# A change to a kernel

A Trainium2 kernel in raw Bass. Each change is traced through the code before it is run; then its result is given, and at the end why.

## The inputs

From the reference program:

~~~python
kernel_name = 'mk_xattn_ffn_d2_seqx_r4_72b4b3'
~~~

The reference program's inputs, by name, type and shape:

~~~text
x: float32 [8, 256, 256]
ctx_1024: float32 [8, 256, 256]
fside_Bx16xSxS2_0: float32 [8, 16, 256, 256]
mask_Bx1xSxS2_ik1: int32 [8, 1, 256, 256]
L0_xattn_W: float32 [256, 256]
L0_xattn_b: float32 [256]
L0_ffn_weight: float32 [256, 256]
L1_xattn_Wq: float32 [256, 256]
L1_xattn_Wk: float32 [256, 256]
L1_xattn_Wv: float32 [256, 256]
L1_xattn_Wo: float32 [256, 256]
L1_xattn_W1: float32 [1024, 256]
L1_xattn_b1: float32 [1024]
L1_xattn_W2: float32 [256, 1024]
L1_xattn_b2: float32 [256]
L1_xattn_g1: float32 [256]
L1_xattn_be1: float32 [256]
L1_xattn_g2: float32 [256]
L1_xattn_be2: float32 [256]
L1_ffn_Wr: float32 [256, 8]
L1_ffn_W1: float32 [8, 256, 1024]
L1_ffn_b1: float32 [8, 1024]
L1_ffn_W2: float32 [8, 1024, 256]
L1_ffn_b2: float32 [8, 256]
~~~

## The kernel

This version passes the check below. Parts that the changes do not touch are left out, as marked.

~~~python
from contextlib import ExitStack
from collections import namedtuple
import numpy as np
import concourse.bass as bass
from concourse import mybir
ALU = mybir.AluOpType
ACT = mybir.ActivationFunctionType
AX_X = mybir.AxisListType.X
F32 = mybir.dt.float32
F32R = mybir.dt.float32r
BF16 = mybir.dt.bfloat16
I32 = mybir.dt.int32
U32 = mybir.dt.uint32
P = 128
NB, SEQ, D = 8, 256, 256
H, DK = 16, 16
QT = SEQ // P
DC = D // P
FF = 1024
FC = FF // P
NTILE = NB * QT
E = 8
CAP = max(4, -(-NB * SEQ * 2 // E))
ST = CAP // P
EPS = 1e-5
MASKED = -1e30
ROUND = 12582912.0
NBITS = 30
DIGIT = 3
ROUNDS = NBITS // DIGIT
CANDS = 2 ** DIGIT
A, C = "A", "C"
BATCHES = range(NB)
class Quad(namedtuple("Quad", "kind b w")):
    @property
    def c(self):
        return self.w // 2
    @property
    def par(self):
        return self.w % 2
def timetable():
    grid = {}
    for b in BATCHES:
        for w in range(4):
            grid[8 * (b - 1) + (w if b < 2 else 2 * w)] = Quad(A, b, w)
            grid[8 * (b + 1) + (1 + w if b > NB - 3 else 1 + 2 * w)] = Quad(C, b, w)
    return grid
GRID = timetable()
FIRST, LAST = -16, 8 * (NB + 3)
ORDER = [GRID[pos] for pos in sorted(GRID)]
PLACE = {q: pos for pos, q in GRID.items()}
NUMBER = {q: n for n, q in enumerate(ORDER)}
C_ORDER = [q for q in ORDER if q.kind == C]
C_NUMBER = {q: n for n, q in enumerate(C_ORDER)}
MAX_TILE = {(q, half): (2 * [p for p in ORDER if p.par == q.par].index(q) + half) % 3 for q in ORDER for half in range(2)}
CHUNKS = [(q.kind, q.b, q.c) for q in ORDER if q.par == 1]
CHUNK_NO = {k: n for n, k in enumerate(CHUNKS)}
BEFORE_PROBS = [0 if n < 4 else CHUNK_NO[ORDER[n - 4].kind, ORDER[n - 4].b, ORDER[n - 4].c] + 1 for n in range(len(ORDER))]
def values_place(kind, b, c):
    return PLACE[Quad(kind, b, 2 * c + 1)] + 1
def values_step(kind, b, c):
    return 2 * values_place(kind, b, c) + 1
def normalised_by(step):
    return sum(values_step(*k) <= step for k in CHUNKS)
def jobs_before(step, first):
    return sum(16 * b + first < step for b in BATCHES)
def wait(eng, sem, value):
    if value > 0:
        eng.wait_ge(sem, value)
def build(nc, a, out):
    with ExitStack() as ctx:
        def sb(name, shape, dt=F32):
            return ctx.enter_context(nc.sbuf_tensor(name, shape, dt))
        def psum(name, shape=(P, 512), dt=F32):
            return ctx.enter_context(nc.psum_tensor(name, list(shape), dt))
        def sem(name):
            return ctx.enter_context(nc.semaphore(name))
        normed_dram = nc.dram_tensor("normed_dram", [NB * SEQ, D], F32).ap()
# ... lines 79 to 90 left out
        ident = sb("ident", [P, P])
        ident_b = sb("ident_b", [P, P], BF16)
        half_neg = sb("half_neg", [P, QT])
        st6 = {k: sb(f"st6_{k}", [P, QT, 6]) for k in "ABCFGR"}
# ... lines 95 to 106 left out
        def lay(name, shape, dt=F32):
            return layer_memory.enter_context(nc.sbuf_tensor(name, shape, dt))
# ... lines 109 to 113 left out
        probs = lay("probs", [P, 4, 4, QT, SEQ])
        row_max = [[lay(f"row_max_{par}{n}", [P, QT, P]) for n in range(3)] for par in range(2)]
        mask_int = lay("mask_int", [P, 2, QT * SEQ], I32)
        mask_bf = lay("mask_bf", [P, 2, 2, QT * SEQ], BF16)
# ... lines 118 to 140 left out
        with ExitStack() as start_memory:
            def start(name, shape):
                return start_memory.enter_context(nc.sbuf_tensor(name, shape, F32))
# ... lines 144 to 162 left out
        kept = sb("kept", [P, CANDS, E])
        count = sb("count", [P, E])
        flag = sb("flag", [P, NTILE, CANDS - 1, E], BF16)
        above = sb("above", [P, NTILE, E], BF16)
# ... lines 167 to 195 left out
        ps_m = [psum(f"ps_m{i}") for i in range(2)]
# ... lines 197 to 213 left out
        S = {n: sem(n) for n in (
            "const_b", "const_done", "wb_step", "wb_T", "wb_copied", "mask_ready", "x_biased",
            "qa_T", "q_ready_a", "wa_out", "x1_ready", "hb_T", "hb_T_copied", "had_out", "q_step", "q_capped",
            "q_int_ready", "q_int_T", "q_int_T_copied", "tern_out", "yq_ready", "x2_ready",
# ... lines 218 to 225 left out
        def chunk_number(kind, b, c):
            return CHUNK_NO[kind, b, c]
        def quad_of(pos):
            return GRID.get(pos)
        def number(quad):
            return NUMBER[quad]
        def half_number(quad, half):
            return 2 * NUMBER[quad] + half
        def group(quad, half):
            return (PLACE[quad] - 1 + half) % 2
        def previous_half(step):
            pos, half = divmod(step - 1, 2)
            return quad_of(pos + 1), half
        def upto(b):
            return min(max(b + 1, 0), NB)
        def pe_transposes(bank, src, idn, last_sem):
            for c in range(DC):
                for t in range(QT):
                    ins = nc.tensor.matmul(bank[:, (c * QT + t) * P:(c * QT + t + 1) * P],
                                           src[:, t, c * P:(c + 1) * P], idn[:, :],
                                           start=True, stop=True, is_transpose=True)
            ins.then_inc(last_sem, 1)
        def pe_token_major(bank, actT, weight, last_sem):
            for t in range(QT):
                for c in range(DC):
                    ins = nc.tensor.matmul(bank[:, t * D:(t + 1) * D], actT[:, c, t * P:(t + 1) * P],
                                           weight[:, c, :], start=(c == 0), stop=(c == DC - 1))
            ins.then_inc(last_sem, 1)
        def pe_feature_major(bank, actT, weight, last_sem):
            for o in range(DC):
                for c in range(DC):
                    ins = nc.tensor.matmul(bank[:, o * SEQ:(o + 1) * SEQ], weight[:, c, o * P:(o + 1) * P],
                                           actT[:, c, :], start=(c == 0), stop=(c == DC - 1))
            ins.then_inc(last_sem, 1)
        def queries(q):
            return q_op[q.kind][q.b % 2][:, q.c, q.par, :]
        def keys(q):
            return (k_op_a if q.kind == A else k_op_c[q.b % 2])[:, q.c, q.par, :]
        def pe_wait_maximum(pe, q, half):
            wait(pe, max_taken, half_number(q, half))
            if half == 0:
                if q.w == 0:
                    pe.wait_ge(S["q_ready_a"] if q.kind == A else S["q_ready_c"], q.b + 1)
                    if q.kind == C:
                        pe.wait_ge(S["k_ready"], q.b + 1)
                if q.kind == A:
                    pe.wait_ge(ld[f"k_a{q.w}"], 16 * (q.b + 1))
                    pe.wait_ge(S["mask_ready"], q.b + 1)
        def pe_maximum_scores(q, j, qt):
            r = slice(32 * j, 32 * j + 32)
            return nc.tensor.matmul(row_scores[:, j % 2, qt * SEQ:(qt + 1) * SEQ], queries(q)[r, qt * P:(qt + 1) * P],
                                    keys(q)[r, :], start=(q.kind == C and qt == 0), stop=(qt == QT - 1))
        def pe_wait_scores(pe, q, half):
            n = number(q)
            if half == 0:
                before = ORDER[n - 1] if n else None
            else:
                before = q
            if before is not None and before.kind == A:
                pe.wait_ge(exp_done, 2 * number(before) + 2 - half)
            elif before is not None:
                pe.wait_ge(bias_added, 2 * C_NUMBER[before] + 2 - half)
        def pe_scores(q, j, kb):
            r = slice(32 * j, 32 * j + 32)
            return nc.tensor.matmul(key_scores[:, j % 2, kb * SEQ:(kb + 1) * SEQ], keys(q)[r, kb * P:(kb + 1) * P],
                                    queries(q)[r, :], start=(q.kind == C and kb == 0), stop=(kb == QT - 1))
        def pe_mask(bank, q, way):
            nc.tensor.matmul(bank, ident_b[:, :], mask_bf[:, q.b % 2, way, :], start=True, stop=False)
        def pe_round(pe, now, then, half):
            if then is not None:
                pe_wait_maximum(pe, then, half)
                if then.kind == A:
                    for n in range(2):
                        pe_mask(row_scores[:, n, :], then, 0)
            if now is not None:
                pe_wait_scores(pe, now, half)
                if now.kind == A:
                    for n in range(2):
                        pe_mask(key_scores[:, n, :], now, 1)
                pe.wait_ge(max_added, half_number(now, half) + 1)
            for t in range(QT):
                if then is not None:
                    for j in heads_of(group(then, half)):
                        ins_then = pe_maximum_scores(then, j, t)
                if now is not None:
                    for j in heads_of(group(now, half)):
                        ins_now = pe_scores(now, j, t)
            if then is not None:
                ins_then.then_inc(max_scores, 1)
            if now is not None:
                ins_now.then_inc(scores_ready, 1)
        def pe_maximum_rows(pe, q, half):
            n = half_number(q, half)
            pe.wait_ge(max_taken, n + 1)
            wait(pe, max_added, n)
            for qt in range(QT):
                ins = nc.tensor.matmul(ps_r[:, qt * P:(qt + 1) * P], row_max[q.par][MAX_TILE[q, half]][:, qt, :], ident[:, :],
                                       start=True, stop=True, is_transpose=True)
            ins.then_inc(max_rows, 1)
        def pe_values(pe, q):
            last = number(q)
            first = NUMBER[Quad(q.kind, q.b, q.w - 1)]
            bank, v = ps_v, v_op[q.kind]
            step = values_step(q.kind, q.b, q.c)
            pe.wait_ge(exp_done, 2 * last + 2)
            wait(pe, norm_done, chunk_number(q.kind, q.b, q.c))
            if q.kind == A:
                pe.wait_ge(ld["v_a"], 16 * (q.b + 1))
            else:
                pe.wait_ge(S["v_ready"], q.b + 1)
            wait(pe, S["x1_ready"], jobs_before(step, 2))
            wait(pe, S["y_ready"], jobs_before(step, 36))
            wait(pe, S["gelu_done"], jobs_before(step, 42) + jobs_before(step, 45))
            for what in ("values", "sums"):
                col = 0 if what == "values" else SEQ
                for par in range(2):
                    for kb in range(QT):
                        for j in range(4):
                            f = q.c * P + 32 * j
                            left = v[:, par, kb, f:f + 32] if what == "values" else ones_op[:, par, :]
                            ins = nc.tensor.matmul(bank[32 * j:32 * j + 32, col:col + SEQ], left,
                                                   probs[:, (first, last)[par] % 4, j, kb, :],
                                                   start=(par == 0 and kb == 0), stop=(par == 1 and kb == 1))
            ins.then_inc(pv_done, 1)
        def pe_f1(pe, f, n):
            bank = ps_m[1] if n % 2 == 0 else ps_v
            for hc in (2 * n, 2 * n + 1):
                for c in range(DC):
                    ins = nc.tensor.matmul(bank[:, (hc % 2) * SEQ:(hc % 2 + 1) * SEQ],
                                           w_1[:, c, hc * P:(hc + 1) * P], zT[:, c, :],
                                           start=(c == 0), stop=(c == DC - 1))
            ins.then_inc(S["f1_out"], 1)
        def pe_f2(pe, f, quarter):
            t, half = divmod(quarter, 2)
            for hc in range(half * FC // 2, (half + 1) * FC // 2):
                ins = nc.tensor.matmul(ps_m[1][:, t * D:(t + 1) * D], hidT[:, hc, t * P:(t + 1) * P],
                                       w_2[:, hc, :], start=(hc == 0), stop=(hc == FC - 1))
            if quarter == 3:
                ins.then_inc(S["f2_out"], 1)
        def pe_side(pe, i, s):
            p, r, v, f, o = i + 2, i, i - 1, i - 2, i - 3
            step = 16 * i + s
            if s in (0, 3, 5) and o in BATCHES:
                pe_f2(pe, o, {0: 1, 3: 2, 5: 3}[s])
            if s == 2 and r in BATCHES:
                wait(pe, S["gelu_done"], 2 * jobs_before(step, 45))
                wait(pe, S["y_ready"], jobs_before(step, 36))
                pe.wait_ge(norm_done, normalised_by(step))
                if r == 0:
                    pe.wait_ge(ld["w"], 16 * N_WEIGHTS)
                pe_token_major(ps_v, attnT[A], w_a, S["wa_out"])
            if s == 2 and p in BATCHES:
                pe.wait_ge(ln_done["A"], p + 1)
                wait(pe, S["q_ready_a"], p)
                wait(pe, S["q_ready_c"], upto(i - 1))
                if p >= 2:
                    pe.wait_ge(S["wb_copied"], 2)
                pe_transposes(ps_m[0], nrm["A"], ident, S["qa_T"])
            if s == 3 and i == -1:
                pe_start(pe)
            if s == 3 and v in BATCHES:
                pe.wait_ge(S["q_ready_a"], upto(p))
                pe.wait_ge(S["q_ready_c"], v + 1)
                pe_token_major(ps_m[0], ctxT_c, w_v, S["v_out"])
            if s == 4 and r in BATCHES:
                pe.wait_ge(ln_done["B"], r + 1)
                pe.wait_ge(S["q_ready_a"], upto(p))
                wait(pe, S["v_ready"], upto(v))
                pe_transposes(ps_m[0], nrm["B"], ident, S["hb_T"])
            if s == 4 and f in BATCHES:
                wait(pe, S["x1_ready"], jobs_before(step, 2))
                pe.wait_ge(norm_done, normalised_by(step))
                wait(pe, S["gelu_done"], 2 * jobs_before(step, 45))
                pe_token_major(ps_v, attnT[C], w_o, S["wo_out"])
            if s == 5 and r in BATCHES:
                pe.wait_ge(S["hb_T_copied"], r + 1)
                pe_token_major(ps_m[0], hbT, had, S["had_out"])
            if s == 7 and f in BATCHES:
                pe.wait_ge(ln_done["F"], f + 1)
                wait(pe, S["yf_ready"], f)
                pe_transposes(ps_m[1], nrm["F"], ident, S["z_T"])
            if s == 7 and r in BATCHES:
                pe.wait_ge(S["q_int_ready"], r + 1)
                for c in range(DC):
                    for t in range(QT):
                        ins = nc.tensor.matmul(ps_m0_bf16(c * QT + t), q_int[:, t, c * P:(c + 1) * P],
                                               ident_b[:, :], start=True, stop=True, is_transpose=True)
                ins.then_inc(S["q_int_T"], 1)
            if s == 8 and r in BATCHES:
                pe.wait_ge(S["q_int_T_copied"], r + 1)
                pe_token_major(ps_m[0], q_intT, w_b_ternT, S["tern_out"])
            if s == 8 and f in BATCHES:
                pe.wait_ge(S["z_T_copied"], f + 1)
                pe_f1(pe, f, 0)
            if s == 10 and f in BATCHES:
                wait(pe, norm_done, normalised_by(step))
                pe.wait_ge(S["y_ready"], f + 1)
                wait(pe, S["x1_ready"], jobs_before(step, 2))
                pe_f1(pe, f, 1)
            if s == 10 and r in BATCHES:
                pe.wait_ge(ld["ctxT_c"], 16 * (r + 1))
                pe.wait_ge(S["yq_ready"], r + 1)
                pe_feature_major(ps_m[0], ctxT_c, w_k, S["k_out"])
            if s == 11 and o in BATCHES:
                pe.wait_ge(ln_done["R"], o + 1)
                wait(pe, S["k_ready"], upto(r))
                wait(pe, S["v_ready"], upto(v))
                wait(pe, S["logit_ready"], o)
                pe_transposes(ps_m[0], nrm["R"], ident, S["xr_T"])
            if s == 12 and o in BATCHES:
                pe.wait_ge(S["xr_T_copied"], o + 1)
                for t in range(QT):
                    for c in range(DC):
                        ins = nc.tensor.matmul(ps_m[0][:, t * E:(t + 1) * E], xrT[:, c, t * P:(t + 1) * P],
                                               w_r[:, c, :], start=(c == 0), stop=(c == DC - 1))
                ins.then_inc(S["logit_out"], 1)
            if s == 12 and f in BATCHES:
                pe.wait_ge(S["gelu_done"], 2 * f + 1)
                pe_f1(pe, f, 2)
            if s == 13 and r in BATCHES:
                pe.wait_ge(ln_done["C"], r + 1)
                pe.wait_ge(S["k_ready"], r + 1)
                wait(pe, S["logit_ready"], upto(o))
                pe_transposes(ps_m[0], nrm_c[r % 2], ident, S["xc_T"])
            if s == 13 and f in BATCHES:
                wait(pe, norm_done, normalised_by(step))
                pe_f1(pe, f, 3)
            if s == 14 and r in BATCHES:
                pe.wait_ge(S["xc_T_copied"], r + 1)
                pe_feature_major(ps_m[0], xcT, w_q, S["q_out"])
            if s == 14 and f in BATCHES:
                pe.wait_ge(S["gelu_done"], 2 * f + 2)
                pe_f2(pe, f, 0)
        def ps_m0_bf16(i):
            return ps_m[0][:, 0:256].bitcast(BF16)[:, i * P:(i + 1) * P]
        def pe_layers(pe):
            for step in range(2 * FIRST, 2 * LAST):
                pos, half = divmod(step, 2)
                now, then, past = quad_of(pos), quad_of(pos + 1), quad_of(pos - 1)
                maximised, of_half = previous_half(step)
                if now is not None or then is not None:
                    pe_round(pe, now, then, half)
                if maximised is not None:
                    pe_maximum_rows(pe, maximised, of_half)
                if half == 1 and past is not None and past.par == 1:
                    pe_values(pe, past)
                pe_side(pe, *divmod(step, 16))
        def ve_take_maximum(ve, q, half):
            n = number(q)
            ve.wait_ge(max_scores, 2 * n + half + 1)
            first = DK * (1 - q.par)
            g = group(q, half)
            of = row_max[q.par][MAX_TILE[q, half]][:, :, :].rearrange("p t (j r) -> p j t r", j=4)[:, 2 * g:2 * g + 2, :, first]
            if q.kind == A:
                nc.vector.tensor_reduce(of, row_scores[:, :, :].rearrange("p j (t k) -> p j t k", t=QT), AX_X, ALU.max
                                        ).then_inc(max_taken, 1)
                return
            m = C_NUMBER[q]
            ve.wait_ge(ld[f"bias_q{m % 2}"], 16 * (m // 2 + 1))
            for j in range(2):
                for qt in range(QT):
                    ins = nc.vector.tensor_tensor_reduce(
                        row_scores[:, j, qt * SEQ:(qt + 1) * SEQ], row_scores[:, j, qt * SEQ:(qt + 1) * SEQ], bias_q[:, m % 2, 2 * g + j, qt, :],
                        1.0, -3.0e38, ALU.add, ALU.max, of[:, j, qt:qt + 1])
            ins.then_inc(max_taken, 1)
        def ve_add_maximum(ve, q, half):
            g = group(q, half)
            r = slice(64 * g, 64 * g + 64)
            ve.wait_ge(max_rows, half_number(q, half) + 1)
            nc.vector.tensor_tensor(queries(q)[r, :], ps_r[r, 0:SEQ], queries(q)[r, :], ALU.add).then_inc(max_added, 1)
        def heads_of(g):
            return range(2 * g, 2 * g + 2)
        def heads(q, half):
            return slice(2 * group(q, half), 2 * group(q, half) + 2)
        def ve_add_bias(ve, q, half):
            n, m = number(q), C_NUMBER[q]
            ve.wait_ge(scores_ready, 2 * n + half + 1)
            if half == 0:
                ve.wait_ge(ld[f"bias_k{m % 2}"], 16 * (m // 2 + 1))
                wait(ve, pv_done, BEFORE_PROBS[n])
            nc.vector.tensor_tensor(probs[:, n % 4, heads(q, half), :, :].rearrange("p j t q -> p j (t q)"), key_scores[:, :, :],
                                    bias_k[:, m % 2, heads(q, half), :, :].rearrange("p j t q -> p j (t q)"),
                                    ALU.add).then_inc(bias_added, 1)
        def ve_normalise(ve, q):
            n = chunk_number(q.kind, q.b, q.c)
            ve.wait_ge(pv_done, n + 1)
            if q.c == 0:
                wait(ve, S["wa_out"] if q.kind == A else S["wo_out"], q.b)
            nc.vector.reciprocal(attnT[q.kind][:, q.c, :], ps_v[:, SEQ:2 * SEQ]).then_inc(inv_ready, 1)
            ve.wait_ge(inv_ready, n + 1)
            nc.vector.tensor_tensor(attnT[q.kind][:, q.c, :], ps_v[:, 0:SEQ], attnT[q.kind][:, q.c, :],
                                    ALU.mult).then_inc(norm_done, 1)
        def ve_ln_stats(ve, k, b, src):
            for t in range(QT):
                ins = nc.vector.bn_stats(st6[k][:, t, :], src(t))
            ins.then_inc(ln_bn[k], 1)
            ve.wait_ge(ln_bn[k], b + 1)
            for t in range(QT):
                ins = nc.vector.bn_aggr(mv[k][:, t, :], st6[k][:, t, :])
            ins.then_inc(ln_stats[k], 1)
        def ve_ln_apply(ve, k, b, dst, src):
            ve.wait_ge(ln_rstd[k], b + 1)
            for t in range(QT):
                ins = nc.vector.tensor_scalar(dst[:, t, :], src(t), mv[k][:, t, 0:1], rstd[k][:, t:t + 1],
                                              ALU.subtract, ALU.mult)
            ins.then_inc(ln_done[k], 1)
        def xtile(b):
            return lambda t: x_all[:, 2 * b + t, :]
        def xpair(b):
            return x_all[:, 2 * b:2 * b + 2, :]
        def ve_side(ve, i, s):
            p, r, f, o = i + 2, i, i - 2, i - 3
            if s == 0 and p in BATCHES:
                ve.wait_ge(ld["x0" if p == 0 else "x1" if p == 1 else "x"], 16)
                ve_ln_stats(ve, "A", p, xtile(p))
            if s == 1 and p in BATCHES:
                wait(ve, S["qa_T"], p)
                wait(ve, S["z_T"], p - 4)
                ve_ln_apply(ve, "A", p, nrm["A"], xtile(p))
            if s == 4 and i == -2:
                ve_start(ve)
            if s == 2 and r in BATCHES:
                ve.wait_ge(S["wa_out"], r + 1)
                ve.wait_ge(S["x_biased"], r + 1)
                nc.vector.tensor_tensor(xpair(r), ps_v[:, :].rearrange("p (t d) -> p t d", t=QT),
                                        xpair(r), ALU.add).then_inc(S["x1_ready"], 1)
                ve.wait_ge(S["x1_ready"], r + 1)
                ve_ln_stats(ve, "B", r, xtile(r))
            if s == 3 and r in BATCHES:
                wait(ve, S["hb_T"], r)
                wait(ve, S["x3_ready"], r - 3)
                ve_ln_apply(ve, "B", r, nrm["B"], xtile(r))
            if s == 4 and f in BATCHES:
                ve.wait_ge(S["wo_out"], f + 1)
                wait(ve, ln_done["G"], f - 1)
                nc.vector.tensor_tensor(y_attn[f % 2][:, :, :], ps_v[:, :].rearrange("p (t d) -> p t d", t=QT),
                                        nrm_c[f % 2][:, :, :], ALU.add).then_inc(S["y_ready"], 1)
                ve.wait_ge(S["y_ready"], f + 1)
                ve_ln_stats(ve, "F", f, lambda t: y_attn[f % 2][:, t, :])
            if s == 5 and f in BATCHES:
                wait(ve, S["z_T"], f)
                wait(ve, S["qa_T"], min(p + 1, NB))
                ve_ln_apply(ve, "F", f, nrm["F"], lambda t: y_attn[f % 2][:, t, :])
            if s == 6 and o in BATCHES:
                ve.wait_ge(S["f2_out"], o + 1)
                ve.wait_ge(S["yb_ready"], o + 1)
                nc.vector.tensor_tensor(y_attn[o % 2][:, :, :], ps_m[1][:, :].rearrange("p (t d) -> p t d", t=QT),
                                        y_attn[o % 2][:, :, :], ALU.add).then_inc(S["yf_ready"], 1)
                ve.wait_ge(S["yf_ready"], o + 1)
                ve_ln_stats(ve, "G", o, lambda t: y_attn[o % 2][:, t, :])
            if s == 5 and r in BATCHES:
                ve.wait_ge(S["had_out"], r + 1)
                nc.vector.tensor_reduce(q_amax[:, :], ps_m[0][:, :].rearrange("p (t d) -> p t d", t=QT), AX_X,
                                        ALU.max, apply_absolute_value=True).then_inc(S["q_step"], 1)
                ve.wait_ge(S["q_step"], r * 4 + 1)
                nc.vector.tensor_scalar(q_scale[:, :], q_amax[:, :], 1e-5, 1.0 / 7.0,
                                        ALU.max, ALU.mult).then_inc(S["q_step"], 1)
                ve.wait_ge(S["q_step"], r * 4 + 2)
                nc.vector.reciprocal(q_inv[:, :], q_scale[:, :]).then_inc(S["q_step"], 1)
                ve.wait_ge(S["q_step"], r * 4 + 3)
                wait(ve, S["x2_ready"], r)
                for t in range(QT):
                    ins = nc.vector.tensor_scalar(q_rnd[:, t, :], ps_m[0][:, t * D:(t + 1) * D], q_inv[:, t:t + 1],
                                                  ROUND, ALU.mult, ALU.add)
                ins.then_inc(S["q_step"], 1)
            if s == 6 and r in BATCHES:
                ve.wait_ge(S["q_step"], r * 4 + 4)
                nc.vector.tensor_scalar(q_rnd[:, :, :], q_rnd[:, :, :], -ROUND, 7.0,
                                        ALU.add, ALU.min).then_inc(S["q_capped"], 1)
                ve.wait_ge(S["q_capped"], r + 1)
                wait(ve, S["q_int_T"], r)
                nc.vector.tensor_scalar(q_int[:, :, :], q_rnd[:, :, :], -8.0, None,
                                        ALU.max).then_inc(S["q_int_ready"], 1)
            if s == 7 and o in BATCHES:
                wait(ve, S["x3_ready"], o)
                wait(ve, S["hb_T"], min(r + 1, NB))
                ve_ln_apply(ve, "G", o, nrm["G"], lambda t: y_attn[o % 2][:, t, :])
            if s == 9 and o in BATCHES:
                ve.wait_ge(S["x3_ready"], o + 1)
                ve_ln_stats(ve, "R", o, xtile(o))
            if s == 8 and r in BATCHES:
                ve.wait_ge(S["tern_out"], r + 1)
                for t in range(QT):
                    ins = nc.vector.scalar_tensor_tensor(q_rnd[:, t, :], ps_m[0][:, t * D:(t + 1) * D],
                                                         q_scale[:, t:t + 1], w_b_row[:, :], ALU.mult, ALU.mult)
                ins.then_inc(S["yq_ready"], 1)
            if s == 10 and o in BATCHES:
                wait(ve, S["xr_T"], o)
                wait(ve, S["stored_n"], 16 * o)
                ve_ln_apply(ve, "R", o, nrm["R"], xtile(o))
            if s == 10 and r in BATCHES:
                ve.wait_ge(S["x2_ready"], r + 1)
                ve_ln_stats(ve, "C", r, xtile(r))
            if s == 12 and o in BATCHES:
                ve.wait_ge(S["logit_out"], o + 1)
                nc.vector.tensor_copy(logits[:, 2 * o:2 * o + 2, :],
                                      ps_m[0][:, 0:QT * E].rearrange("p (t e) -> p t e", t=QT)
                                      ).then_inc(S["logit_ready"], 1)
            if s == 11 and r in BATCHES:
                wait(ve, S["y_ready"], r - 1)
                ve_ln_apply(ve, "C", r, nrm_c[r % 2], xtile(r))
        def ve_layers(ve):
            for step in range(2 * FIRST, 2 * LAST):
                pos, half = divmod(step, 2)
                now, then, past = quad_of(pos), quad_of(pos + 1), quad_of(pos - 1)
                maximised, of_half = previous_half(step)
                if then is not None:
                    ve_take_maximum(ve, then, half)
                if now is not None and now.kind == C:
                    ve_add_bias(ve, now, half)
                if maximised is not None:
                    ve_add_maximum(ve, maximised, of_half)
                ve_side(ve, *divmod(step, 16))
                if half == 1 and past is not None and past.par == 1:
                    ve_normalise(ve, past)
        def ac_exponentials(ac, q, half):
            n = number(q)
            of = probs[:, n % 4, heads(q, half), :, :].rearrange("p j t q -> p j (t q)")
            if q.kind == A:
                ac.wait_ge(scores_ready, 2 * n + half + 1)
                wait(ac, pv_done, BEFORE_PROBS[n])
                nc.scalar.activation(of, key_scores[:, :, :], ACT.Exp).then_inc(exp_done, 1)
            else:
                ac.wait_ge(bias_added, 2 * C_NUMBER[q] + half + 1)
                nc.scalar.activation(of, of, ACT.Exp).then_inc(exp_done, 1)
        def ac_queries(ac, kind, b, bank, ready):
            dst = q_op[kind][b % 2]
            for par in range(2):
                ins = nc.scalar.activation(dst[:, :, par, :], bank[:, :].rearrange("p (c q) -> p c q", c=DC), ACT.Copy,
                                           scale=sides[:, par:par + 1])
            ins.then_inc(ready, 1)
        def flat(tile):
            return tile[:, :, :].rearrange("p c q -> p (c q)")
        def ac_gelu(ac, f, n):
            for hc in range(4 * n, 4 * n + 4):
                bank = ps_m[1] if hc // 2 % 2 == 0 else ps_v
                ins = nc.scalar.activation(hidT[:, hc, :], bank[:, (hc % 2) * SEQ:(hc % 2 + 1) * SEQ],
                                           ACT.Gelu, bias=cols[:, 2 * DC + hc:2 * DC + hc + 1])
            ins.then_inc(S["gelu_done"], 1)
        def ac_side(ac, i, s):
            p, r, v, f, o = i + 2, i, i - 1, i - 2, i - 3
            if s == 3 and i == -1:
                ac_start(ac)
            if s == 2 and p in BATCHES:
                ac.wait_ge(S["qa_T"], p + 1)
                ac_queries(ac, A, p, ps_m[0], S["q_ready_a"])
            if s == 3 and v in BATCHES:
                ac.wait_ge(S["v_out"], v + 1)
# ... lines 674 to 716 left out
        def ac_layers(ac):
            for pos in range(FIRST, LAST):
                i, k = divmod(pos, 8)
                now = quad_of(pos)
                for half in range(2):
                    if now is not None:
                        ac_exponentials(ac, now, half)
                    ac_side(ac, i, 2 * k + half)
        def po_rstd(po, k, b):
            po.wait_ge(ln_stats[k], b + 1)
            nc.gpsimd.tensor_scalar(var_eps[k][:, :], mv[k][:, :, 1], EPS, None, ALU.add).then_inc(ln_eps[k], 1)
            po.wait_ge(ln_eps[k], b + 1)
            nc.gpsimd.tensor_tensor(rstd[k][:, :], var_eps[k][:, :], half_neg[:, :], ALU.pow).then_inc(ln_rstd[k], 1)
        def po_masks(po, p):
            po.wait_ge(ld["mask"], 16 * (p + 1))
            if p >= 2:
                po.wait_ge(scores_ready, 2 * NUMBER[Quad(A, p - 2, 3)] + 2)
            nc.gpsimd.tensor_scalar(mask_bf[:, p % 2, :, :], mask_int[:, :, :], 0, MASKED,
                                    ALU.is_equal, ALU.mult).then_inc(S["mask_ready"], 1)
# ... lines 736 to 775 left out
        def po_layers(po):
            for pos in range(FIRST, LAST):
                i, k = divmod(pos, 8)
                po_side(po, i, 2 * k)
                po_side(po, i, 2 * k + 1)
        def ve_constants(ve):
            nc.vector.tensor_copy(ident_b[:, :], ident[:, :]).then_inc(S["const_b"], 1)
        N_START = 11
        def ve_start(ve):
            done = [0]
            def step(ins):
                ins.then_inc(S["wb_step"], 1)
                done[0] += 1
                ve.wait_ge(S["wb_step"], done[0])
            ve.wait_ge(ld["w_b"], 16)
            step(nc.vector.tensor_reduce(w_b_abs[:, :], w_b[:, :, :], AX_X, ALU.add, apply_absolute_value=True))
            step(nc.vector.tensor_scalar(w_b_scale[:, :], w_b_abs[:, :], 1.0 / D, 1e-5, ALU.mult, ALU.max))
            step(nc.vector.tensor_scalar(w_b_half[:, :, 0], w_b_scale[:, :], 0.5, None, ALU.mult))
# ... lines 794 to 800 left out
        def pe_start(pe):
            pe.wait_ge(S["wb_step"], N_START)
            pe.wait_ge(S["q_ready_a"], 2)
            pe_transposes(ps_m[0], w_b_tern, ident, S["wb_T"])
            for c in range(DC):
                ins = nc.tensor.matmul(ps_m[1][:, c * P:(c + 1) * P], w_b_bc[:, c, :], ident[:, :],
                                       start=True, stop=True)
            ins.then_inc(S["wb_T"], 1)
        def ac_start(ac):
            ac.wait_ge(S["wb_T"], 2)
            nc.scalar.copy(flat(w_b_ternT), ps_m[0][:, :]).then_inc(S["wb_copied"], 1)
            nc.scalar.copy(w_b_row[:, :], ps_m[1][:, 0:D]).then_inc(S["wb_copied"], 1)
        def po_start(po):
            nc.gpsimd.memset(half_neg[:, :], -0.5).then_inc(S["const_done"], 1)
            for par in range(2):
                for n in range(3):
                    nc.gpsimd.memset(row_max[par][n][:, :, :], 0.0).then_inc(S["const_done"], 1)
            nc.gpsimd.memset(v_op[C][:, :, :, :], 0.0).then_inc(S["const_done"], 1)
            po.wait_ge(S["const_done"], 8)
# ... lines 820 to 822 left out
        def tok(ap):
            return ap[:, :, :].rearrange("p t e -> p (t e)")
        def every_tile(ap):
            return ap[:, :, :].to_broadcast([P, NTILE, E])
        def every_expert(ap):
            return ap[:, :, :].to_broadcast([P, NTILE, E])
        N_ROUTE = 5 + 6
        def ve_route(ve):
            done = [0]
            def step(ins):
                ins.then_inc(S["rt_step"], 1)
                done[0] += 1
                ve.wait_ge(S["rt_step"], done[0])
# ... lines 836 to 855 left out
        def ac_route(ac):
            ac.wait_ge(S["rt_step"], 2)
            nc.scalar.activation(rt_exp[:, :, :], rt_shift[:, :, :], ACT.Exp).then_inc(S["rt_exp"], 1)
# ... lines 859 to 884 left out
        def pe_threshold(pe):
            pe.wait_ge(S["rt_step"], N_ROUTE - 1)
            with pe.Fori(0, ROUNDS) as n:
                for t in range(NTILE):
                    if t % (NTILE // 2) == 0:
                        pe.wait_ge(S["flag_ready"], n * 2 + 1 + t // (NTILE // 2))
                    ins = nc.tensor.matmul(ps_m[0][:, 0:(CANDS - 1) * E], ones_b[:, :],
                                           flag[:, t, :, :].rearrange("p k e -> p (k e)"),
                                           start=(t == 0), stop=(t == NTILE - 1))
                ins.then_inc(S["rank_count"], 1)
        def pe_ranks(flags, last_sem):
            nc.tensor.matmul(ps_m[1][:, 0:P], upper_b[:, :], tok(flags), start=True, stop=False)
            for t in range(NTILE - 1):
                rest = NTILE - 1 - t
                ins = nc.tensor.matmul(ps_m[1][:, (t + 1) * E:P].rearrange("p (t e) -> p t e", e=E), ones_b[:, :],
                                       flags[:, t:t + 1, :].to_broadcast([P, rest, E]),
                                       start=False, stop=(rest == 1))
            ins.then_inc(last_sem, 1)
        def ve_slots(ve):
            n0 = 4 * ROUNDS
            done = [n0]
            def step(ins):
                ins.then_inc(S["rank_step"], 1)
                done[0] += 1
                ve.wait_ge(S["rank_step"], done[0])
            step(nc.vector.tensor_tensor(above[:, :, :], score[:, :, :], every_tile(cur), ALU.is_gt))
            step(nc.vector.tensor_tensor(equal[:, :, :], score[:, :, :], every_tile(cur), ALU.is_equal))
            ve.wait_ge(S["sel_out"], 2)
            step(nc.vector.tensor_reduce(count[:, :], ps_m[0][:, 0:P].rearrange("p (t e) -> p e t", t=NTILE),
                                         AX_X, ALU.add))
            step(nc.vector.tensor_scalar(room[:, 0, :], count[:, :], -1.0, float(CAP), ALU.mult, ALU.add))
            step(nc.vector.tensor_tensor(early[:, :, :], ps_m[1][:, 0:P].rearrange("p (t e) -> p t e", e=E),
                                         every_tile(room), ALU.is_lt))
# ... lines 918 to 936 left out
        def pe_slots(pe):
            n0 = 4 * ROUNDS
            pe.wait_ge(S["rank_step"], n0 + 2)
            nc.tensor.matmul(ps_m[0][:, 0:P], ones_b[:, :], tok(above), start=True, stop=True).then_inc(S["sel_out"], 1)
            pe_ranks(equal, S["sel_out"])
            pe.wait_ge(S["rank_step"], n0 + 7)
            pe_ranks(chosen, S["slot_out"])
        def ve_onehot(ve, e):
            wait(ve, S["comp_out"], e)
            nc.vector.tensor_tensor(block_info[:, :, :, :],
                                    in_block[:, :, bass.ds(e, 1), :].rearrange("p t o s -> p t (o s)")
                                    .rearrange("p t (s o) -> p t s o", o=1).to_broadcast([P, NTILE, ST, 5]),
                                    info[:, :, bass.ds(e, 1), :].to_broadcast([P, NTILE, ST, 5]), ALU.mult)
            nc.vector.tensor_tensor(onehot[:, :, :], place[:, :, bass.ds(e, 1)].to_broadcast([P, NTILE, P]),
                                    moe_f32[:, 2 * P:3 * P].rearrange("p (o s) -> p o s", o=1).to_broadcast([P, NTILE, P]),
                                    ALU.is_equal).then_inc(S["onehot_ready"], 1)
        def ve_slot_tokens(ve, e):
            ve.wait_ge(S["comp_out"], e + 1)
            nc.vector.tensor_copy(comp[:, :, :], ps_c[:, 0:ST * 5].rearrange("p (s c) -> p s c", c=5)
                                  ).then_inc(S["comp_copied"], 1)
            ve.wait_ge(S["comp_copied"], e + 1)
            wait(ve, S["scattered"], (e - 3) * 16 * ST)
            nc.vector.scalar_tensor_tensor(idx[e % 4][:, :], comp[:, :, 0], float(P), comp[:, :, 1],
                                           ALU.mult, ALU.add).then_inc(S["idx_ready"], 1)
            nc.vector.tensor_tensor(gate1[:, :], comp[:, :, 2], comp[:, :, 3], ALU.add).then_inc(S["gate_step"], 1)
            ve.wait_ge(S["gate_step"], e + 1)
            nc.vector.tensor_tensor(gate[e % 4][:, :], gate1[:, :], comp[:, :, 4], ALU.add).then_inc(S["gate_ready"], 1)
        def ve_split_tokens(ve, e):
            ve.wait_ge(S["xT_hi"], e + 1)
            for c in range(DC):
                ins = nc.vector.tensor_tensor(xT_l[:, c, :], ps_m[c][:, :], xT_h[:, c, :].bitcast(F32), ALU.subtract)
            ins.then_inc(S["xT_ready"], 1)
        def ve_first(ve):
            ve_onehot(ve, 0)
            ve_slot_tokens(ve, 0)
            ve_onehot(ve, 1)
            ve_slot_tokens(ve, 1)
            ve_onehot(ve, 2)
            ve_split_tokens(ve, 0)
# ... lines 976 to 996 left out
        def ve_low_w2(ve, e, n):
            ve.wait_ge(S["w2_hi"], 4 * e + n + 1)
            nc.vector.tensor_tensor(w2_l[:, 2 * n:2 * n + 2, :], w2e[:, 2 * n:2 * n + 2, :],
                                    w2_h[:, 2 * n:2 * n + 2, :].bitcast(F32), ALU.subtract).then_inc(S["w2_lo"], 1)
        def pe_compact(pe, e):
            pe.wait_ge(S["onehot_ready"], e + 1)
            wait(pe, S["comp_copied"], e)
            for t in range(NTILE):
                ins = nc.tensor.matmul(ps_c[:, 0:ST * 5], onehot[:, t, :],
                                       block_info[:, t, :, :].rearrange("p s c -> p (s c)"),
                                       start=(t == 0), stop=(t == NTILE - 1))
            ins.then_inc(S["comp_out"], 1)
        def pe_gathered(pe, e):
            pe.wait_ge(S["gathered"], (e + 1) * 16 * ST)
            wait(pe, S["xT_ready"], e)
            for c in range(DC):
                for st in range(ST):
                    ins = nc.tensor.matmul(ps_m[c][:, st * P:(st + 1) * P], xg[:, st, c * P:(c + 1) * P], ident[:, :],
                                           start=True, stop=True, is_transpose=True)
            ins.then_inc(S["xg_T"], 1)
        def pe_expert(pe, e):
            pe.wait_ge(S["xT_ready"], e + 1)
            pe.wait_ge(S["w1_lo"], e + 1)
            for hc in range(FC):
# ... lines 1021 to 1023 left out
                for c in range(DC):
                    for w, xT in ((w1_h, xT_h), (w1_h, xT_l), (w1_l, xT_h)):
                        ins = nc.tensor.matmul(ps_h[hc % 3][:, :], w[:, c, cols_h], xT[:, c, :],
                                               start=(n == 0), stop=(n == 3 * DC - 1))
                        n += 1
# ... lines 1029 to 1032 left out
            for i in range(2):
# ... lines 1034 to 1036 left out
                for st in (2 * i, 2 * i + 1):
                    n = 0
                    for hc in range(FC):
                        if st == 0:
                            pe.wait_ge(S["hid_ready"], e * FC + hc + 1)
                        for hid, w in ((hid_h, w2_h), (hid_h, w2_l), (hid_l, w2_h)):
                            ins = nc.tensor.matmul(ps_e[i][:, (st % 2) * D:(st % 2 + 1) * D],
                                                   hid[:, hc, st * P:(st + 1) * P], w[:, hc, :],
                                                   start=(n == 0), stop=(n == 3 * FC - 1))
                            n += 1
                ins.then_inc(S["w2_out"], 1)
        def ac_split_tokens(ac, e):
            ac.wait_ge(S["xg_T"], e + 1)
            for c in range(DC):
                ins = nc.scalar.copy(xT_h[:, c, :], ps_m[c][:, :])
            ins.then_inc(S["xT_hi"], 1)
        def ac_high_w1(ac, e, parts):
            for n in parts:
                half = slice((n % 2) * 512, (n % 2 + 1) * 512)
                nc.scalar.copy(w1_h[:, n // 2, half], w1e[:, n // 2, half]).then_inc(S["w1_hi"], 1)
        def ac_high_w2(ac, e, n):
            nc.scalar.copy(w2_h[:, 2 * n:2 * n + 2, :], w2e[:, 2 * n:2 * n + 2, :]).then_inc(S["w2_hi"], 1)
        def ac_first(ac):
            wait(ac, ld["w1e"], 16)
            ac_high_w1(ac, 0, range(4))
            ac_split_tokens(ac, 0)
# ... lines 1063 to 1088 left out
        def po_gather(po, e):
            po.wait_ge(S["idx_ready"], e + 1)
            wait(po, S["xg_T"], e)
            for st in range(ST):
                nc.gpsimd.indirect_dma_start(xg[:, st, :], None, normed_dram,
                                             bass.IndirectOffsetOnAxis(ap=idx[e % 4][:, st:st + 1], axis=0)
                                             ).then_inc(S["gathered"], 16)
        def po_low_w1(po, e):
            for n in range(4):
                half = slice((n % 2) * 512, (n % 2 + 1) * 512)
                po.wait_ge(S["w1_hi"], 4 * e + n + 1)
                ins = nc.gpsimd.tensor_tensor(w1_l[:, n // 2, half], w1e[:, n // 2, half],
                                              w1_h[:, n // 2, half].bitcast(F32), ALU.subtract)
            ins.then_inc(S["w1_lo"], 1)
        def po_scatter(po, e, i):
            for st in (2 * i, 2 * i + 1):
                po.wait_ge(S["y_gated"], 2 * e + i + 1)
                wait(po, S["scattered"], e * ST * 16)
                nc.gpsimd.indirect_dma_start(out, bass.IndirectOffsetOnAxis(ap=idx[e % 4][:, st:st + 1], axis=0),
                                             y_g[:, st, :], None, compute_op=ALU.add).then_inc(S["scattered"], 16)
        def po_first(po):
            po_low_w1(po, 0)
            po_gather(po, 0)
        def po_expert(po, e):
            if e + 1 < E:
                po_gather(po, e + 1)
            if e > 0:
                po_scatter(po, e - 1, 1)
            if e + 1 < E:
                po_low_w1(po, e + 1)
            po_scatter(po, e, 0)
            if e + 1 == E:
                po_scatter(po, e, 1)
        block = ctx.enter_context(nc.Block())
        @block.sync
        def _(sp):
            tokens = "(b t p) d -> b p t d"
            def load_keys(b, w):
                if b > 0:
                    sp.wait_ge(scores_ready, 2 * NUMBER[Quad(A, b - 1, w)] + 2)
                sp.dma_start(k_op_a[:, w // 2, w % 2, :], a["k_a"][b][:, w // 2, w % 2, :]).then_inc(ld[f"k_a{w}"], 16)
            def load_values(b):
                if b > 0:
                    sp.wait_ge(pv_done, CHUNK_NO[A, b - 1, 1] + 1)
                sp.dma_start(v_op[A][:, :, :, :], a["v_a"][b]).then_inc(ld["v_a"], 16)
            def load_mask(b):
                wait(sp, S["mask_ready"], b)
                sp.dma_start(mask_int[:, :, :], a["mask"][b]).then_inc(ld["mask"], 16)
            def load_context(b):
                wait(sp, S["v_out"], b)
                sp.dma_start(ctxT_c[:, :, :], a["ctxT"][b]).then_inc(ld["ctxT_c"], 16)
            def load_bias(q):
                m = C_NUMBER[q]
                if m == 0:
                    sp.wait_ge(S["wb_copied"], 2)
                if m >= 2:
                    sp.wait_ge(max_taken, 2 * NUMBER[C_ORDER[m - 2]] + 2)
                sp.dma_start(bias_q[:, m % 2, :, :, :], a["bias_q"][q.b, q.w]).then_inc(ld[f"bias_q{m % 2}"], 16)
                if m >= 2:
                    sp.wait_ge(bias_added, 2 * (m - 2) + 2)
                sp.dma_start(bias_k[:, m % 2, :, :, :], a["bias_k"][q.b, q.w]).then_inc(ld[f"bias_k{m % 2}"], 16)
            def store_x(o):
                sp.wait_ge(S["x3_ready"], o + 1)
                sp.dma_start(out.rearrange(tokens, p=P, t=QT)[o], xpair(o)).then_inc(S["stored_x"], 16)
            def store_normed(o):
                sp.wait_ge(ln_done["R"], o + 1)
                sp.dma_start(normed_dram.rearrange(tokens, p=P, t=QT)[o], nrm["R"][:, :, :]).then_inc(S["stored_n"], 16)
# ... lines 1156 to 1200 left out
            def next_weights(e):
                sp.wait_ge(S["w1_lo"], e + 1)
                sp.dma_start(w1e[:, :, :], a["w1e"][e + 1]).then_inc(ld["w1e"], 16)
                sp.wait_ge(S["w2_lo"], 4 * e + 4)
                sp.dma_start(w2e[:, :, :], a["w2e"][e + 1]).then_inc(ld["w2e"], 16)
# ... lines 1206 to 1209 left out
            sp.wait_ge(S["scattered"], 16 * ST * E)
        @block.tensor
        def _(pe):
            pe.wait_ge(ld["const"], 16 * N_CONST)
# ... lines 1214 to 1218 left out
            def first():
                pe_compact(pe, 0)
                pe_compact(pe, 1)
                pe_gathered(pe, 0)
# ... lines 1223 to 1226 left out
        def _(ve):
            ve.wait_ge(ld["const"], 16 * N_CONST)
            ve_constants(ve)
            ve.wait_ge(S["const_done"], 8)
            ve_layers(ve)
            ve_route(ve)
            ve_threshold(ve)
            ve_slots(ve)
            ve.wait_ge(ld["b2e"], 16 * E)
            ve_first(ve)
            for e in range(E):
                ve_expert(ve, e)
        @block.scalar
        def _(ac):
            ac.wait_ge(ld["const"], 16 * N_CONST)
            ac.wait_ge(S["const_done"], 8)
            ac_layers(ac)
            ac_route(ac)
            ac_first(ac)
            for e in range(E):
                ac_expert(ac, e)
        @block.gpsimd
        def _(po):
            po.wait_ge(ld["const"], 16 * N_CONST)
            po_start(po)
            po_layers(po)
            po.wait_ge(S["stored_x"], 16 * NB)
            po.wait_ge(S["stored_n"], 16 * NB)
            po_first(po)
            for e in range(E):
                po_expert(po, e)
N_CONST, N_WEIGHTS, N_MOE_CONST = 4, 9, 3
def kernel(**inputs):
# ... lines 1260 to 1278 left out
    def keys_first(m):
        return m.reshape(m.shape[:-2] + (SEQ, QT, P)).swapaxes(-3, -1)
    def rows_first(m):
        return m.reshape(m.shape[:-2] + (QT, P, SEQ)).swapaxes(-3, -2)
# ... lines 1283 to 1311 left out
    a = {k: nc.dram_tensor(f"in_{k}", v.shape, mybir.dt.from_np(v.dtype), kind="ExternalInput").ap() for k, v in arrays.items()}
    out = nc.dram_tensor("out", [NB * SEQ, D], F32, kind="ExternalOutput").ap()
# ... lines 1314 to 1323 left out
def hadamard(n):
    h = np.ones((1, 1))
    while h.shape[0] < n:
        h = np.block([[h, h], [h, -h]])
    return (h * n ** -0.5).astype(np.float32)
~~~

## The check

Each version is built for the chip and then run in the instruction-level simulator with its race detector on. The run must end, and the outputs must be finite and agree with the reference within bounds. A version can fail by a data race, a semaphore race, a deadlock, NaN or inf, wrong values, a read of memory that it has not written, or a refusal by the build. The simulator fills memory that was never written with NaN and refuses most reads of bytes that still belong to an earlier tile.

## Change 1, to the kernel above

~~~diff
--- before.py
+++ after.py
@@ -458,7 +458,12 @@
                 pe_f2(pe, f, 0)
         def ps_m0_bf16(i):
             return ps_m[0][:, 0:256].bitcast(BF16)[:, i * P:(i + 1) * P]
+        def pe_keep_busy(count):
+            for _ in range(count):
+                nc.tensor.matmul(ps_m[1][:, :], ident_b[:, :], row_max[0][0][:, :, :].rearrange("p t q -> p (t q)").bitcast(BF16),
+                                 start=True, stop=True)
         def pe_layers(pe):
+            pe_keep_busy(16)
             for step in range(2 * FIRST, 2 * LAST):
                 pos, half = divmod(step, 2)
                 now, then, past = quad_of(pos), quad_of(pos + 1), quad_of(pos - 1)
@@ -470,6 +475,8 @@
                 if half == 1 and past is not None and past.par == 1:
                     pe_values(pe, past)
                 pe_side(pe, *divmod(step, 16))
+                if -16 <= step <= 14 and step != -13:
+                    pe_keep_busy(3)
         def ve_take_maximum(ve, q, half):
             n = number(q)
             ve.wait_ge(max_scores, 2 * n + half + 1)
~~~

### Trace

1. Hunk one adds `pe_keep_busy(count)`: matmuls writing all 512 fp32 columns of `ps_m[1]`, with stationary `ident_b` and moving `row_max[0][0]` viewed as BF16. It also calls `pe_keep_busy(16)` before the loop. Hunk two calls `pe_keep_busy(3)` after `pe_side` at steps -16 to 14 except -13. No semaphore is added.

2. Operands: `row_max[0][0]` is [128, 2, 128] fp32, 256 words, so 512 BF16 columns. The output is 128 x 512 fp32, exactly one 2 KiB bank. Both inputs are BF16 in SBUF, and the output is PSUM. The form is legal.

3. Are the bytes written before the first sixteen? `ident_b` comes from `ve_constants` with `const_b`, and `row_max` from the memsets in `po_start` with `const_done`. The PE block's waits after `ld["const"]` lie in lines 1214 to 1218, which are left out. This place stays undecided.

4. Who else uses `ps_m[1]` through step 14? `pe_f1` and `z_T` need f = i - 2 in range, so i of at least 2, step 32 or later. The one early user is `pe_start` at i = -1, s = 3, which is step -13. It writes `ps_m[1][:, 0:256]` and brings `wb_T` to 2. Then `ac_start` does `ac.wait_ge(S["wb_T"], 2)`, copies `ps_m[0]`, and copies `ps_m[1][:, 0:D]` to `w_b_row`, taking `wb_copied` to 2.

5. Calls at -16 to -14 precede `pe_start` on PE. Matmuls complete in program order by the Trainium skill's TensorE page, so its data lands after theirs. Step -13 is skipped. The next call is at step -12. Does PE wait for the two copies before it?

6. Step -12 is pos -6, half 0: now = A b0 w2 (number 2), then = A b0 w3 (number 3). `pe_wait_maximum` needs `max_taken` 6 and the loads and mask. `pe_wait_scores` needs `exp_done` 2*1 + 2 = 4. Then comes `max_added` 4 + 1 = 5. `pe_maximum_rows` takes w2 half 1: `max_taken` 6, `max_added` 5. `pe_side(-1, 4)` has r = -1 and f = -3, so no wait.

7. Could `exp_done` 4 imply the copies? In `ac_layers`, step -13 runs `ac_exponentials(ac, now, half)` first, giving the fourth `exp_done`, then `ac_side`, which calls `ac_start`. The increment stands before the copies and covers neither. `max_taken` and `max_added` come from Vector, whose printed work up to there waits on no `wb_copied`. PE's first such wait is `pe.wait_ge(S["wb_copied"], 2)` at s = 2 with p >= 2, step 2.

8. So at step -12 three PE writes to `ps_m[1]` and the ScalarE read into `w_b_row` are unordered: same bank, all quadrants. The PSUM page says such an overlap raises `PSUM_COLLISION` and spoils the read. If PE wins outright, `w_b_row` takes other numbers.

9. The moving operand: which Vector writes hit `row_max[0][0]`? Par-0 quads sit at pos -8, -6, 0, 2, 8, with k = 0 to 4. Tile (2k + half) % 3 is 0 for k=0 half 0 (step -18), k=1 half 1 (step -13), k=3 half 0 (step 2), k=4 half 1 (step 15).

10. Step -18: PE waits `max_taken` 1 at step -17, before the call at -16, so that one is closed. Step -13: no call there, and `max_taken` 6 at step -12 closes it. Earlier calls reading the tile precede the `max_scores` increment that Vector waits for.

11. Step 2: then = A b1 w2, number 6, half number 12; its take raises `max_taken` to 13. After the round, `pe_maximum_rows` handles number 5 half 1, n = 11, and waits only for 12. `pe_side(0, 2)` asks `norm_done` 2, `ld["w"]` 144, `ln_done["A"]` 3, `q_ready_a` 2 and `wb_copied` 2; Vector's `ln_done["A"]` apply belongs to its step 1, before this take. Nothing orders the call's read after the reduction's write of columns 16, 48, 80 or 112 of its group: a second race. Step 15's write lies after the last call at 14 and is ordered through `max_scores`.

12. Side effect: low halves of fp32 maxima read as BF16 can form NaN patterns from step -16 on. They land only in `ps_m[1]`, which later groups start afresh with `start=True`, so an output reaches them only through the race of step 8.

13. Forecast: the unordered PE write against the ScalarE read of `ps_m[1]` at step -12 ranks first, since the missing order is there on any schedule. The `row_max[0][0]` race at step 2 follows. Wrong `w_b_row` values or a NaN on the way are secondary possibilities. A data race is expected.

Verdict before the run: it fails with a data race (chance of passing: 4 in 100).

### Result

The version produced NaN or inf.

~~~text
NonfiniteError: row_max_00 has 2 nan elements, 0.0030517578125%
~~~

## Trying a fix

Step 12 found these NaN patterns; its harmlessness fails because the operand itself is refused. The message's 2 elements of 65536, the BF16 count of `row_max_00`, give its percentage. Repair needs a finite BF16 operand: `ident_b`, broadcast four times. Steps 8 and 11 name races needing cure too.

~~~diff
--- before.py
+++ after.py
@@ -461,5 +461,6 @@
         def pe_keep_busy(count):
             for _ in range(count):
-                nc.tensor.matmul(ps_m[1][:, :], ident_b[:, :], row_max[0][0][:, :, :].rearrange("p t q -> p (t q)").bitcast(BF16),
+                nc.tensor.matmul(ps_m[1][:, :].rearrange("p (t e) -> p t e", e=P), ident_b[:, :],
+                                 ident_b[:, :].rearrange("p (o s) -> p o s", o=1).to_broadcast([P, 4, P]),
                                  start=True, stop=True)
         def pe_layers(pe):
@@ -476,4 +477,6 @@
                     pe_values(pe, past)
                 pe_side(pe, *divmod(step, 16))
+                if step == -12:
+                    pe.wait_ge(S["wb_copied"], 2)
                 if -16 <= step <= 14 and step != -13:
                     pe_keep_busy(3)
~~~

`ident_b` holds only 0 and 1, and nothing printed rewrites it, so the NaN and the `row_max` race both go. The wait at step -12 puts the `ps_m[1]` writes after both copies; `ac_start` needs only PE work up to step -13, so no cycle arises. Remaining risks are that the left-out PE waits do not cover `const_b`, which looks unlikely, and that the broadcast form is refused, although `pe_ranks` uses a similar one. Chance of passing: 90 in 100.

The patched version passed the check.

The run confirms the two hunks together; neither was tested alone, and the patched version was not run on a chip. The first ends the reinterpreted read and, by the code, the `row_max[0][0]` race; the second orders the `ps_m[1]` writes after both copies. All the calls and the 512 columns stay. What is given up is Tensor work from the step -12 fillers on overlapping those copies. That PE waits for `const_b` before the first sixteen calls rests on left-out lines.

## Why change 1 failed

The deciding rule comes from the message: a plain matmul's operand is refused when it has nonfinite elements in the dtype it is read as, though the stored fp32 words need not be NaN. Before the change the printed lines read `row_max` only as fp32, in `pe_maximum_rows`, so no low half was decoded alone.

On a chip this NaN alone would stay in `ps_m[1]`; every printed later group there begins with `start=True` and overwrites, as the PSUM page describes.

The trace in hindsight. Step 12 had the cause in hand but asked only whether the NaN reaches an output, although the check lists "NaN or inf" as a failure of its own. It made no estimate. The take at step -18 leaves 128 x 2 heads x 2 row tiles = 512 maxima in the tile; with evenly spread low bits, about 512 / 256 = 2 low halves would have all eight exponent bits set. The likely reader is therefore the call at step -16, which the message does not name. Step 13 ranked the step -12 race first, though step -16 comes four steps earlier in `pe_layers`.

The race of steps 6 to 8 holds in the printed code: nothing before the step -12 call waits for `wb_copied`. No run showed it. The patched version closes it with `pe.wait_ge(S["wb_copied"], 2)` at step -12. The race of step 11 on `row_max[0][0]` also recounts correctly, was shown by no run, and vanishes with the new operand.

To carry over. When an added matmul reads live fp32 data through a `bitcast(BF16)`, ask at each of its reads whether a low half can decode as NaN or inf, and rank that against races by step, even if the result is thrown away.
